# Cross-attention with output projection, residual and layer norm

A Trainium2 kernel in Tile, and a series of changes to it. Each change is traced through the code, then its result is given.

The kernel processes 64 tiles of 128 rows in pairs: query projection, scores against 77 keys, softmax in each of 16 heads, value product, output projection, residual and layer norm. Projections use float32r high and low parts, and every matmul result passes through one of eight PSUM banks handed out by `bank`. Softmax lives in three rotating `pbuf` buffers, which `maxima`, `exps`, `normalise` and `transp` visit on the vector, scalar, GpSimd and vector engines; DMAs then regroup the transposed blocks for `av`. Pairs 3 to 26 follow the word list `PAIR`, and the last tiles follow `JOINT` and `ORDER`, each word issuing one step. The framework inserts the semaphores from the accesses in the order in which the code makes them.

## The inputs

The reference program's inputs, by name, type and shape:

~~~text
x: float32 [4, 2048, 512]
ctx_1024: float32 [4, 77, 512]
mask_BxSxS2_bk1: bool [4, 2048, 77]
L0_xattn_wq: float32 [512, 512]
L0_xattn_wk: float32 [512, 512]
L0_xattn_wv: float32 [512, 512]
L0_xattn_wo: float32 [512, 512]
L0_xattn_gamma: float32 [512]
L0_xattn_beta: float32 [512]
~~~

## The kernel

This version passes the check below.

~~~python
import contextlib
from contextlib import ExitStack
import concourse.bass as bass
import concourse.tile as tile
from concourse import mybir
from concourse._compat import with_exitstack
F32 = mybir.dt.float32
F32R = mybir.dt.float32r
BF16 = mybir.dt.bfloat16
U8 = mybir.dt.uint8
AF = mybir.ActivationFunctionType
ALU = mybir.AluOpType
AX = mybir.AxisListType
PSUM = bass.MemoryType.PSUM
P = 128
D = 512
H = 16
HD = 32
NK = 77
TAIL_K = 19
NK2 = NK + TAIL_K
NP = H // 2
PW = 160
GH = 4
NG = H // GH
HEADS = [GH * g + j for j in range(GH) for g in range(NG)]
NC_D = D // P
BLK = 256
GRP = 2 * BLK
MASKED = -3.0e38
CEIL = 2.9e38
EPS = 1.0e-5
WARM = 8
NPB = 3
KSCALE = 1.0 / HD**0.5
LATE = 48
CUT = 27
JOIN = 6
HALVES = [slice(0, D // 2), slice(D // 2, D)]
PAIR = """
k-7 q4 S T1.30 D b-3.0 a-3.1 T0.1 b-3.1 T0.3 T1.11 i4 e0.1 T1.10 j4 T1.31 T0.2 O-6 g5 e1.11 O-5 L e0.3 f-7 T0.0 t-1
e0.2 T1.14 Q5 +-6 T1.3 +-5 x-4 e0.0 r0 B T1.1 e1.15 n0 Q6 x-3 s-6 e1.10 e1.1 w-7 e1.14 V-2 e1.3 s-5 q5 k-8 f-8 P-1
t0 w-8 r1 a-2.0 n1
"""
JOINT = """ a24.1 b24.0 b24.1 """
ORDER = """
S54 T54.3 i31 e54.3 T54.0 O49 q58 e54.0 k47 T54.2 T54.1 +49 t53 S55 T55.0 T55.1 Q59 f47 x50 x52 T55.3 e54.2 T55.2
e54.1 j31 r54 n54 O48 q59 s49 P26.9s +48 S56 e55.0 P26.4s e55.2 e55.1 e55.3 T56.1 T56.0 P26.6g P26.0s V25 T56.2 x51
r55 a25.0 a25.1 t54 e56.1 S57 e56.2 T56.3 T57.2 Q62 P26.2g P26.8s n55 e56.3 T57.1 Q60 t55 u49 b25.0 e56.0 P26.3g Q63
e57.1 p49 e57.2 T57.3 T57.0 r56 w47 s48 b25.1 P26.5s x59 e57.3 x53 S58 P26.10s P26.7g P27.7g q62 e57.0 k46 n56 q60
P27.0s q63 u48 p48 T58.1 T58.2 P26.1s P27.1s P26.11s T58.3 e58.1 r57 t56 P27.11s n57 Q61 P27.6s f46 e58.2 T58.0 V26
q61 a26.1 t57 a26.0 x55 f48 e58.0 S59 P27.2s T59.2 P27.5s e58.3 T59.3 e59.3 P27.3s P28.4g P27.8s T59.0 O51 b26.0
P28.11g T59.1 P27.9s +51 P28.6g r58 e59.2 P28.5g O50 P27.10s b26.1 s51 e59.1 P27.4s n58 S60 Y0 u51 +50 P28.0s x57
e59.0 P28.7g P28.10s V27 T60.0 T60.1 a27.0 T60.2 a27.1 T60.3 e60.1 r59 t58 w46 P28.3s P28.9s S61 n59 O52 P28.1s
e60.3 b27.0 s50 T61.0 T61.3 t59 f49 u50 e61.0 e61.3 T61.2 b27.1 T61.1 O53 P28.8s P29.1g P29.9g e61.2 O54 S62 +52
e61.1 +53 s52 x54 r61 P28.2s V28 +54 P29.7g e60.2 x62 T62.1 T62.2 O55 p50 n61 e60.0 T62.3 x56 P29.4s r60 n60 T62.0
t61 v51 M0 P29.8s a28.0 a28.1 b28.1 b28.0 f50 t60 +55 O57 e62.2 P29.6s e62.1 P29.5s P29.10s +57 P30.6g P29.3s
P29.11s k51 P29.2s P29.0s P30.10s P30.1s e62.0 e62.3 u52 v52 S63 V29 P30.2s T63.0 P30.9s P30.5g s53 P30.7g P30.11a
s55 T63.1 r62 a29.1 P30.4s T63.3 P30.0s e63.0 P30.3s n62 b29.1 T63.2 O56 a29.0 b29.0 e63.1 I54 u53 e63.3 P30.8s s57
h63.0 y55 t62 +56 f51 O59 u55 e63.2 x58 O58 x60 k52 m63.0 y54 V30 h63.1 m63.1 I56 U62.7s U62.6s +59 J56 a30.1 u56
U62.4s U62.8s R63.0 U62.9s x61 U62.11s s59 y57 a30.0 u57 +58 u59 b30.1 b30.0 U62.5s z57 R63.1 y53 J54 R63.3 U62.1s
U62.0a R63.2 w48 E63.0a f52 w51 s58 U62.10s O60 U62.3s +60 w50 O61 U62.2a w52 y58 X63 M1 z53 E63.1a v56 v59 s60 z55
+61 y60 E63.2a u54 W62 u58 k56 E63.3a w49 w57 u60 z54 k59 c62 w54 I61 J61 W63 f56 z58 c63 d62 y61 w53 z60 w55 u61
f59 O62 w56 d63 z61 +62 s62 y62 w58 w61 w59 O63 u62 s63 z62 w60 y63 u63 w62 z63 w63
"""
@with_exitstack
def xattn_layernorm(
    ctx: ExitStack,
    tc: tile.TileContext,
    x: bass.AP,
    xT: bass.AP,
    xT0: bass.AP,
    ctxT: bass.AP,
    mask: bass.AP,
    wq: bass.AP,
    wk: bass.AP,
    wv: bass.AP,
    wo: bass.AP,
    gamma: bass.AP,
    beta: bass.AP,
    out: bass.AP,
):
    nc = tc.nc
    NB = mask.shape[0]
    TPB = mask.shape[2]
    NT = NB * TPB
    NBLK = NT // 2
    ctx.enter_context(tc.manual_schedule())
    const = ctx.enter_context(tc.tile_pool(name="const", bufs=1))
    sb = ctx.enter_context(tc.tile_pool(name="sb", bufs=2))
    ps = ctx.enter_context(tc.tile_pool(name="ps", bufs=8, space=PSUM))
    ring, kept, rows, summed = [], set(), {}, set()
    held = {}
    def bank(name):
        while len(ring) % 8 in kept:
            ring.append(ring[-8])
        ring.append(ring[-8] if kept else ps.tile([P, 512], F32, tag="mm", name=name))
        return ring[-1]
    def keep(k):
        rows[k] = bank(f"row_{k}")
        kept.add((len(ring) - 1) % 8)
        nc.scalar.copy(rows[k], (gam, bet)[k])
    const.tile([P, 96], F32, name="pad")
    wqh = const.tile([P, NC_D, D], F32R, name="wqh")
    wql = const.tile([P, NC_D, D], F32R, name="wql")
    woh = const.tile([P, NC_D, D], F32R, name="woh")
    wol = const.tile([P, NC_D, D], F32R, name="wol")
    kct = const.tile([P, NG, NB, NK2], F32, name="kct")
    vsb = const.tile([NK2, NB, D], F32, name="vsb")
    gam = const.tile([P, D], F32, name="gam")
    bet = const.tile([P, D], F32, name="bet")
    small = const.tile([P, 128], F32, name="small")
    ident = const.tile([P, D // 2], F32, name="ident")
    warm = ident.bitcast(BF16)
    ident = ident[:, :P]
    unit = ident.bitcast(F32R)
    mhalf, mneg, gates, meps = small[:, 0:2], small[:, 2:4], small[:, 4:5], small[:, 5:7]
    mcol = small[:, None, 7:8]
    last_st = small[:, 8:20].rearrange("p (n s) -> p n s", n=2)
    pbuf = [const.tile([P, NP, PW], F32, name=f"pbuf{i}") for i in range(NPB)]
    vm = small[:NK2, 64:128].rearrange("p (a r) -> p a r", a=2)
    stage_a = sb.tile([P, 2, NC_D, D], F32, tag="PT", name="stage_a")
    stage_b = sb.tile([P, 2, NC_D, D], F32, tag="PT", name="stage_b")
    ctx_f = sb.tile([P, NC_D, NB, NK2], F32, tag="B0", bufs=1, name="ctx_f")
    ctx_h = sb.tile([P, NC_D, NB, P], F32R, tag="B1", bufs=1, name="ctx_h")
    wvh = [sb.tile([P, D], F32R, tag="o", bufs=8, name=f"wvh{c}") for c in range(NC_D)]
    wv2 = [sb.tile([P, 2, D], F32R, tag=t, name=f"wvl{t}") for t in ("AH", "AL")]
    wvl = [wv2[c // 2][:, c % 2] for c in range(NC_D)]
    ctx_2 = [sb.tile([P, 2, NB, P], F32R, tag=t, name=f"ctx_l{t}") for t in ("AH", "AL")]
    ctx_s = [[ctx_h[:, c], ctx_2[c // 2][:, c % 2]] for c in range(NC_D)]
    def wview(w, c):
        return w[c * P : (c + 1) * P, :]
    def split(hi, lo, src):
        nc.scalar.copy(hi, src)
        nc.vector.tensor_tensor(lo, src, hi.bitcast(F32), ALU.subtract)
    def slot(h):
        g, j = divmod(h, GH)
        return 2 * (NG * (j // 2) + g) + j % 2
    def keys_of(h):
        return slice(TAIL_K, NK2) if h % 2 == 0 else slice(0, NK)
    fx, gx, qd, qp, bat, pts = {}, {}, {}, {}, {}, {}
    scs, nmax, sums, bts, at, pas = {}, {}, {}, {}, {}, {}
    od, pos, mvs, rns, vd, ris, ends, flips = {}, {}, {}, {}, {}, {}, {}, {}
    def load_xT(g, c):
        fx[g, c] = sb.tile([P, 2, GRP], F32, tag="xtf", name=f"xtf_{g}_{c}")
        nc.sync.dma_start(fx[g, c], xT[g, :, c : c + 2])
    def cast_xT(g, c):
        if g not in gx:
            gx[g] = [sb.tile([P, NC_D, GRP], F32R, tag=t, name=f"{t}_{g}") for t in ("xth", "xtl")]
        nc.scalar.copy(gx[g][0][:, c : c + 2], fx[g, c])
    def split_xT(g, c):
        h, l = (a[:, c : c + 2] for a in gx[g])
        nc.gpsimd.tensor_tensor(l, fx.pop((g, c)), h.bitcast(F32), ALU.subtract)
    def q_rows(pq, m, g, rs):
        h, l = gx[g]
        n = 0
        for c in range(NC_D):
            for w, r in ((wqh, h), (wqh, l), (wql, h)):
                wc = w[:, c, m * P : (m + 1) * P]
                if n == 6 and m % 2 and g > JOIN // 4 + 1:
                    for cols in HALVES:
                        nc.tensor.matmul(pq[:, cols], wc, r[:, c, cols], start=False, stop=False)
                else:
                    nc.tensor.matmul(pq, wc, r[:, c, rs], start=(n == 0), stop=(n == 11))
                n += 1
    def q_visit(g, m):
        if g not in qd:
            qd[g] = sb.tile([P, NG, GRP], F32, tag="q", name=f"q_{g}")
        pq = qp[g, m] = bank(f"pq_{g}_{m}")
        if g:
            q_rows(pq, m, g, slice(0, GRP))
        else:
            for i in range(2):
                q_rows(pq[:, i * BLK : (i + 1) * BLK], m + i, 0, slice(BLK, GRP))
    def q_evac(g, m):
        pq = qp.pop((g, m))
        if g:
            nc.vector.tensor_copy(qd[g][:, m, :], pq)
        else:
            nc.vector.tensor_copy(qd[0][:, m : m + 2, BLK:], pq.rearrange("p (m r) -> p m r", m=2))
    def keys_part(pks, m, cs):
        for c in cs:
            n = 0
            for w, i in ((woh, 0), (woh, 1), (wol, 0)):
                nc.tensor.matmul(
                    pks[m][:, : NB * (NK + 1)],
                    w[:, c, m * P : (m + 1) * P],
                    ctx_s[c][i][:, :, : NK + 1],
                    start=(c == 0 and n == 0),
                    stop=(c == NC_D - 1 and n == 2),
                )
                n += 1
    def keys_evac(pks, m):
        for i, eng in ((m, nc.scalar), (m + 1, nc.vector)):
            pk = pks[i][:, : NB * (NK + 1)].rearrange("p (b k) -> p b k", b=NB)[:, :, :NK]
            for dst, src in ((kct[:, i, :, TAIL_K:], pk), (kct[:, i, :, :TAIL_K], pk[:, :, NK - TAIL_K :])):
                if eng is nc.scalar:
                    eng.activation(dst, src, AF.Copy, scale=KSCALE)
                else:
                    eng.tensor_scalar(dst, src, KSCALE, None, ALU.mult)
    def value_rows():
        vi = sb.tile([NK2, 2, 32], F32, tag="o", bufs=8, name="vi")
        for q0 in range(0, NK2, 32):
            for a, (z0, z1) in enumerate(((NK, NK2), (NK - TAIL_K, NK))):
                nc.vector.memset(vi[q0 : q0 + 32, a], 1.0)
                lo, hi = max(z0, q0), min(z1, q0 + 32)
                if lo < hi:
                    nc.vector.memset(vi[q0 : q0 + 32, a, lo - q0 : hi - q0], 0.0)
        nc.vector.transpose(vm, vi)
    def deal_last():
        for a in (ctx_h, *ctx_2):
            dealt = a[:, :, NB - 1, :NK2].rearrange("p c (r k) -> p c r k", k=32)
            nc.scalar.copy(a[:, :, : NB - 1, NK2:], dealt.bitcast(F32))
    def values(r):
        pv = bank(f"pv_{r}")
        n = 0
        for c in range(NC_D):
            for i, v in ((0, wvh), (0, wvl), (1, wvh)):
                nc.tensor.matmul(pv, ctx_s[c][i][:, r, :], v[c], start=(n == 0), stop=(n == 11))
                n += 1
        vd[r] = pv
    def values_evac(r):
        pv = vd.pop(r)
        for b, p0, k0, n in ((r, 0, 0, NK2), (NB - 1, NK2, 32 * r, 32)):
            src, dst = (a.rearrange("p (q a d) -> p q a d", a=2, d=HD) for a in (pv[p0 : p0 + n], vsb[k0 : k0 + n, b]))
            rows_of = vm[k0 : k0 + n, :, 0][:, None, :, None].to_broadcast((n, NP, 2, HD))
            nc.vector.tensor_tensor(dst, src, rows_of, ALU.mult)
    def load_wv():
        for c in range(NC_D):
            nc.sync.dma_start(stage_b[:, 0, c], wview(wv, c))
            nc.gpsimd.dma_start(wvh[c], wview(wv, c))
    def gate(src):
        nc.gpsimd.tensor_copy(gates, src)
    def split_wv():
        for c in range(NC_D):
            nc.vector.tensor_tensor(wvl[c], stage_b[:, 0, c], wvh[c].bitcast(F32), ALU.subtract)
    def load_wo():
        for c in range(NC_D):
            nc.sync.dma_start(stage_b[:, 1, c], wview(wo, c))
        nc.gpsimd.dma_start(woh, wo.rearrange("(c p) e -> p c e", p=P))
        nc.sync.dma_start(gam, gamma.to_broadcast((P, D)))
        nc.sync.dma_start(bet, beta.to_broadcast((P, D)))
    def split_wo(c):
        nc.gpsimd.tensor_tensor(wol[:, c], stage_b[:, 1, c], woh[:, c].bitcast(F32), ALU.subtract)
    def load_mask(b):
        m8 = sb.tile([P, TPB, NK2], U8, tag="m8", bufs=1, name=f"m8_{b}")
        nc.sync.dma_start(m8, mask[b])
        mb = sb.tile([P, TPB, NK2], BF16, tag="mb", name=f"mb_{b}")
        bat[b] = (mb, m8)
    def mask_bias(b, ts=slice(0, TPB)):
        mb, m8 = bat[b]
        nc.vector.tensor_scalar(mb[:, ts], m8[:, ts], MASKED, None, ALU.mult)
    def mask_quarter(b, i):
        mb, m8 = bat[b]
        ts = slice(i * TPB // 4, (i + 1) * TPB // 4)
        nc.vector.tensor_tensor(mb[:, ts], m8[:, ts], mcol.to_broadcast((P, TPB // 4, NK2)), ALU.mult)
    def scores(t):
        nmax[t] = sb.tile([P, H], F32, tag="nm", bufs=3, name=f"nm_{t}")
        sums[t] = sb.tile([P, H], F32, tag="sum", bufs=3, name=f"sum_{t}")
        sc = [bank(f"sc_{t}_{j}") for j in range(GH)]
        scs[t] = {(g, j): sc[j][:, g * NK : (g + 1) * NK] for g in range(NG) for j in range(GH)}
        for g in range(NG):
            for half in range(0, P, P // 2):
                for j in range(GH):
                    score(t, g, j, half, P // 2)
    def score(t, g, j, r0, n):
        q = slice(HD * j, HD * (j + 1))
        at = (t % 4) * P + r0
        nc.tensor.matmul(
            scs[t][g, j][r0 : r0 + n],
            qd[t // 4][q, g, at : at + n],
            kct[q, g, t // TPB, keys_of(j)],
            start=True,
            stop=True,
        )
    def scores_pair(b):
        for t in (2 * b, 2 * b + 1):
            nmax[t] = sb.tile([P, H], F32, tag="nm", bufs=3, name=f"nm_{t}")
            sums[t] = sb.tile([P, H], F32, tag="sum", bufs=3, name=f"sum_{t}")
            scs[t] = {}
        own = [bank(f"sc_{b}_{j}") for j in range(GH)]
        both = [bank(f"sc_{b}_{j}") for j in ("e", "f")]
        units = []
        for j in range(GH):
            mine = [(2 * b, g) for g in range(NG)] + [(2 * b + 1, g) for g in range(NG)]
            for i, (t, g) in enumerate(mine):
                bk, at = (own[j], i) if i < 6 else (both[j // 2], 2 * (j % 2) + i - 6)
                scs[t][g, j] = bk[:, at * NK : (at + 1) * NK]
            units.append(mine[6:] + mine[:6] if j % 2 == 0 else mine)
        for i in range(6):
            for half in range(0, P, P // 2):
                for j in range(GH):
                    score(*units[j][i], j, half, P // 2)
        held[b] = units
    def scores_rest(b):
        units = held.pop(b)
        for i in (6, 7):
            for js in ((0, 2), (3, 1)):
                for half in range(0, P, P // 2):
                    for j in js:
                        score(*units[j][i], j, half, P // 2)
    def maxima(t, lo, hi):
        pb = pbuf[t % NPB]
        mb = bat[t // TPB][0]
        nm = nmax[t]
        for h in HEADS[lo:hi]:
            g, j = divmod(h, GH)
            i = slot(h)
            nc.vector.tensor_tensor_reduce(
                pb[:, i // 2, (i % 2) * NK : (i % 2 + 1) * NK],
                scs[t][g, j],
                mb[:, t % TPB, keys_of(h)],
                -1.0,
                CEIL,
                ALU.add,
                ALU.min,
                accum_out=nm[:, i : i + 1],
            )
    def exps(t, lo, hi):
        pb = pbuf[t % NPB]
        for i in map(slot, HEADS[lo:hi]):
            p = pb[:, i // 2, (i % 2) * NK : (i % 2 + 1) * NK]
            nc.scalar.activation(
                p, p, AF.Exp, bias=nmax[t][:, i : i + 1], scale=-1.0, accum_out=sums[t][:, i : i + 1]
            )
    def recip(t):
        ris[t] = sb.tile([P, H], F32, tag="ri", bufs=3, name=f"ri_{t}")
        nc.vector.reciprocal(ris[t], sums[t])
    def normalise(t):
        pv = pbuf[t % NPB][:, :, : 2 * NK].rearrange("p q (a k) -> p q a k", a=2)
        rv = ris[t].rearrange("p (q a) -> p q a", a=2)[:, :, :, None]
        nc.gpsimd.tensor_tensor(pv, pv, rv.to_broadcast((P, NP, 2, NK)), ALU.mult)
    def half_view(ap, r):
        return ap[:, r * H // 2 : (r + 1) * H // 2]
    def recip_half(t, r):
        if t not in ris:
            ris[t] = sb.tile([P, H], F32, tag="ri", bufs=3, name=f"ri_{t}")
        nc.vector.reciprocal(half_view(ris[t], r), half_view(sums[t], r))
    def normalise_half(t, r):
        pv = pbuf[t % NPB][:, r * NG : (r + 1) * NG, : 2 * NK].rearrange("p q (a k) -> p q a k", a=2)
        rv = half_view(ris[t], r).rearrange("p (q a) -> p q a", a=2)[:, :, :, None]
        nc.gpsimd.tensor_tensor(pv, pv, rv.to_broadcast((P, NG, 2, NK)), ALU.mult)
    def transp(t):
        b, tt = divmod(t, 2)
        if b not in bts:
            bts[b] = sb.tile([P, 5, 2 * NP * 32], F32, tag=f"B{b % 2}", bufs=1, name=f"B_{b}")
        if b < NBLK - 1:
            bt = bts[b].rearrange("p c (q t r) -> p c q t r", q=NP, t=2)[:, :, :, tt, :]
        else:
            bt = bts[b].rearrange("p c (t q r) -> p c q t r", q=NP, t=2)[:, :, :, tt, :]
        nc.vector.transpose(
            bt.rearrange("p c q r -> p q c r"),
            pbuf[t % NPB].rearrange("p q (c r) -> p q c r", c=5),
        )
    def regroup_part(b, n, queue, cols=slice(0, 2 * NP * 32)):
        if b not in pts:
            pts[b] = sb.tile([P, 4, 2, 2 * NP * 32], F32, tag="PT", name=f"PT_{b}")
        c, i = divmod(n, 4)
        bt = bts[b][32 * i : 32 * i + 32, :, cols]
        src = bt[:, 2:3].to_broadcast((32, 2, cols.stop - cols.start)) if c == 2 else bt[:, c : c + 4 : 3]
        queue.dma_start(pts[b][32 * c : 32 * c + 32, i, :, cols], src)
    def regroup(b):
        for n in range(12):
            regroup_part(b, n, nc.sync)
    def regroup_tile(t, n, queue):
        tt = t % 2
        regroup_part(t // 2, n, queue, slice(tt * NP * 32, (tt + 1) * NP * 32))
    def flip(t, i):
        pr = flips[t, i] = bank(f"pr_{t}_{i}")
        for k in range(GH):
            q, a = divmod(GH * i + k, 2)
            nc.tensor.transpose(pr[:NK, k * P : (k + 1) * P], pbuf[t % NPB][:, q, a * NK : (a + 1) * NK], ident)
    def flipped(t):
        b, tt = divmod(t, 2)
        if b not in pts:
            pts[b] = sb.tile([P, 4, 2, 2 * NP * 32], F32, tag="PT", name=f"PT_{b}")
        return pts[b].rearrange("p i a (t x r) -> p (i a) t x r", t=2, r=P)[:NK, :, tt]
    def flip_evac(t, i, copy):
        rows_of = flips[t, i][:NK].rearrange("p (q a r) -> p q a r", q=2, a=2)
        copy(flipped(t)[:, 2 * i : 2 * i + 2], rows_of)
    def av(b):
        pt = pts[b].rearrange("p i a (q t r) -> p i a q t r", q=NP, t=2)
        for i in range(2):
            pas[b, i] = bank(f"pa_{b}_{i}")
        for g in range(NG):
            for j in range(GH):
                h = g * GH + j
                nc.tensor.matmul(
                    pas[b, g // 2][HD * j : HD * (j + 1), (g % 2) * BLK : (g % 2 + 1) * BLK],
                    vsb[:, 2 * b // TPB, HD * h : HD * (h + 1)],
                    pt[:NK2, :, h % 2, slot(h) // 2].rearrange("p i t r -> p t i r"),
                    start=True,
                    stop=True,
                )
    def av_flipped(t):
        b, tt = divmod(t, 2)
        pas[b, tt] = bank(f"pa_{b}_{tt}")
        turned = spare(NG - 1)[:NK]
        for g in range(NG):
            for j in range(GH):
                h = g * GH + j
                nc.tensor.matmul(
                    pas[b, tt][HD * j : HD * (j + 1), g * P : (g + 1) * P],
                    (turned if h % 2 else vsb[:NK, NB - 1])[:, HD * h : HD * (h + 1)],
                    flipped(t)[:, slot(h) // 2, slot(h) % 2],
                    start=True,
                    stop=True,
                )
    def av_tile(t):
        if (t, 0) in flips:
            av_flipped(t)
            return
        b, tt = divmod(t, 2)
        pt = pts[b].rearrange("p i a (t q r) -> p i a t q r", q=NP, t=2)
        pas[b, tt] = bank(f"pa_{b}_{tt}")
        for g in range(NG):
            for j in range(GH):
                h = g * GH + j
                nc.tensor.matmul(
                    pas[b, tt][HD * j : HD * (j + 1), g * P : (g + 1) * P],
                    vsb[:, t // TPB, HD * h : HD * (h + 1)],
                    pt[:NK2, :, h % 2, tt, slot(h) // 2],
                    start=True,
                    stop=True,
                )
    def at_part(b, k, i, by_tile):
        if by_tile:
            return at[b][k][:, :, i * P : (i + 1) * P], pas[b, i].rearrange("p (m r) -> p m r", m=NG)
        return at[b][k][:, 2 * i : 2 * i + 2], pas[b, i].rearrange("p (m r) -> p m r", m=2)
    def av_hi(b, i, by_tile=False):
        if b not in at:
            at[b] = [sb.tile([P, NG, BLK], F32R, tag=t, name=f"{t}_{b}") for t in ("AH", "AL")]
        nc.scalar.copy(*at_part(b, 0, i, by_tile))
    def av_lo(b, i, by_tile=False):
        hv, pv = at_part(b, 0, i, by_tile)
        nc.vector.tensor_tensor(at_part(b, 1, i, by_tile)[0], pv, hv.bitcast(F32), ALU.subtract)
    def place(t):
        if t < NT - 8:
            od[t] = sb.tile([P, D], F32, tag="o", bufs=8, name=f"o_{t}")
        elif t < NT - 4:
            if 0 not in ends:
                ends[0] = sb.tile([P, NC_D, GRP], F32R, tag="xth", name="o_end").bitcast(F32)
            od[t] = ends[0][:, t % 4]
        else:
            if t // 2 not in ends:
                ends[t // 2] = sb.tile([P, 2, GRP], F32, tag="xtf", name=f"o_end_{t}")
            od[t] = ends[t // 2][:, t % 2]
    def load_x(t):
        place(t)
        nc.sync.dma_start(od[t], x[t * P : (t + 1) * P, :])
    def resid(t):
        pos[t] = bank(f"po_{t}")
        if t < NT - 4:
            nc.tensor.matmul(pos[t], ident, od[t], start=True, stop=False)
            return
        place(t)
        for c in range(NC_D):
            for n, part in enumerate(gx[t // 4]):
                rows_t = part[:, c, t % 4 * P : (t % 4 + 1) * P]
                nc.tensor.matmul(pos[t][:, c * P : (c + 1) * P], rows_t, unit, start=(c == 0 and n == 0), stop=False)
    def o_proj(t):
        b, tt = divmod(t, 2)
        rs = slice(tt * P, tt * P + P)
        ah, al = at[b]
        first = t not in pos
        if first:
            pos[t] = bank(f"po_{t}")
        prods = [(n == 2, c, a, w) for c in range(NC_D) for n, (a, w) in enumerate(((ah, woh), (ah, wol), (al, woh)))]
        if t >= 2 * CUT:
            prods.sort(key=lambda p: p[0])
        halves = [slice(0, D)] if t < NT - 1 else HALVES
        for cols in halves:
            for n, (_, c, a, w) in enumerate(prods):
                go = first and n == 0 and cols.start == 0
                done = n == 11 and cols.stop == D
                nc.tensor.matmul(pos[t][:, cols], a[:, c, rs], w[:, c, cols], start=go, stop=done)
    def residual(t):
        nc.vector.tensor_tensor(od[t], pos.pop(t), od[t], ALU.add)
    def moments(t):
        b, tt = divmod(t, 2)
        st = sb.tile([P, 6], F32, tag="st", bufs=3, name=f"st_{t}")
        nc.vector.bn_stats(st, od[t])
        if tt == 0:
            mvs[b] = sb.tile([P, 2, 2], F32, tag="mv", bufs=3, name=f"mv_{b}")
            rns[b] = sb.tile([P, 2, 2], F32, tag="rn", bufs=3, name=f"rn_{b}")
        mv, rn = mvs[b], rns[b]
        nc.vector.bn_aggr(mv[:, tt, :], st)
        if tt == 1:
            nc.gpsimd.tensor_tensor(rn[:, 0, :], mv[:, :, 1], meps, ALU.add)
            nc.gpsimd.tensor_tensor(rn[:, 0, :], rn[:, 0, :], mhalf, ALU.pow)
            nc.gpsimd.tensor_tensor(rn[:, 1, :], mv[:, :, 0], rn[:, 0, :], ALU.mult)
            nc.gpsimd.tensor_tensor(rn[:, 1, :], rn[:, 1, :], mneg, ALU.mult)
    def scale(t):
        o = od[t]
        tt = t % 2
        rn = rns[t // 2]
        nc.scalar.activation(o, o, AF.Identity, bias=rn[:, 1, tt : tt + 1], scale=rn[:, 0, tt : tt + 1])
    def affine(t):
        o = od[t]
        nc.gpsimd.tensor_tensor(o, o, gam, ALU.mult)
        nc.gpsimd.tensor_tensor(o, o, bet, ALU.add)
    def store(t):
        nc.sync.dma_start(out[t * P : (t + 1) * P, :], od.pop(t))
    def moments_one(t):
        if t < NT - 1:
            st = sb.tile([P, 6], F32, tag="st", bufs=3, name=f"st_{t}")
            nc.vector.bn_stats(st, pos.get(t, od[t]))
        else:
            st = last_st
            for n, cols in enumerate(HALVES):
                nc.vector.bn_stats(st[:, n], pos.get(t, od[t])[:, cols])
        mvs[t, 1] = sb.tile([P, 4], F32, tag="mvt", bufs=64 - LATE, name=f"mvt_{t}")
        nc.vector.bn_aggr(mvs[t, 1][:, :2], st)
    def spare(i):
        if "spare" not in ends:
            ends["spare"] = sb.tile([P, NG, GRP], F32, tag="q", name="spare")
        return ends["spare"][:, i]
    def turn_values():
        v = spare(NG - 1)
        nc.sync.dma_start(v[:TAIL_K], vsb[NK:, NB - 1])
        nc.sync.dma_start(v[TAIL_K:NK], vsb[: NK - TAIL_K, NB - 1])
    def act_mean(t):
        mvs[t, 1] = sb.tile([P, 4], F32, tag="mvt", bufs=64 - LATE, name=f"mvt_{t}")
        nc.scalar.activation(
            spare(t % (NG - 1)), pos.get(t, od[t]), AF.Identity, scale=1.0 / D, accum_out=mvs[t, 1][:, 0:1]
        )
    def act_squares(t):
        mv = mvs[t, 1]
        nc.scalar.activation(
            spare(t % (NG - 1)), pos.get(t, od[t]), AF.Square, bias=mv[:, 0:1], scale=-1.0, accum_out=mv[:, 1:2]
        )
        summed.add(t)
    def rsqrt_one(t):
        mv = mvs[t, 1]
        if t in summed:
            nc.gpsimd.tensor_scalar(mv[:, 2:3], mv[:, 1:2], 1.0 / D, meps[:, :1], ALU.mult, ALU.add)
        else:
            nc.gpsimd.tensor_tensor(mv[:, 2:3], mv[:, 1:2], meps[:, :1], ALU.add)
        nc.gpsimd.tensor_tensor(mv[:, 2:3], mv[:, 2:3], mhalf[:, :1], ALU.pow)
    def bias_one(t):
        mv = mvs[t, 1]
        nc.gpsimd.tensor_tensor(mv[:, 3:4], mv[:, 0:1], mv[:, 2:3], ALU.mult)
        nc.gpsimd.tensor_tensor(mv[:, 3:4], mv[:, 3:4], mneg[:, :1], ALU.mult)
    def scale_one(t):
        mv = mvs[t, 1]
        nc.scalar.activation(od[t], pos.pop(t, od[t]), AF.Identity, bias=mv[:, 3:4], scale=mv[:, 2:3])
    def pool_scale(t):
        mv = mvs[t, 1]
        nc.gpsimd.tensor_scalar(od[t], od[t], mv[:, 0:1], mv[:, 2:3], ALU.subtract, ALU.mult)
    def stretch(t):
        nc.scalar.activation(od[t], od[t], AF.Identity, scale=mvs[t, 1][:, 2:3])
    def shift(t):
        nc.gpsimd.tensor_tensor(od[t], od[t], bet, ALU.add)
    def centre(t):
        row = gam if t in pos else rows.get(0, gam)
        nc.vector.scalar_tensor_tensor(od[t], pos.pop(t, od[t]), mvs[t, 1][:, 0:1], row, ALU.subtract, ALU.mult)
    def finish_last(t):
        for cols, queue in zip(HALVES, (nc.sync, nc.scalar)):
            o = od[t][:, cols]
            nc.vector.scalar_tensor_tensor(o, o, mvs[t, 1][:, 2:3], rows.get(1, bet)[:, cols], ALU.mult, ALU.add)
            queue.dma_start(out[t * P : (t + 1) * P, cols], o)
    def finish(t):
        nc.vector.scalar_tensor_tensor(od[t], od[t], mvs[t, 1][:, 2:3], rows.get(1, bet), ALU.mult, ALU.add)
    nc.gpsimd.memset(ident[:, : P // 2], 0.0)
    nc.gpsimd.memset(mhalf, -0.5)
    nc.gpsimd.memset(mneg, -1.0)
    nc.gpsimd.memset(meps, EPS)
    nc.gpsimd.memset(mcol, MASKED)
    for pb in pbuf:
        nc.gpsimd.memset(pb[:, :, 2 * NK :], 0.0)
    pw = bank("pw")
    for i in range(WARM):
        nc.tensor.matmul(pw, warm[:, :P], warm[:, None, :P].to_broadcast((P, 4, P)), start=True, stop=True)
    for i in range(18):
        nc.tensor.matmul(pw[:, :32], warm[:, :P], warm[:, :32], start=True, stop=True)
    for c in range(0, NC_D, 2):
        fx[0, c] = sb.tile([P, 2, GRP], F32, tag="xtf", name=f"xtf_0_{c}")
    gx[0] = [sb.tile([P, NC_D, GRP], F32R, tag=t, name=f"{t}_0") for t in ("xth", "xtl")]
    qd[0] = sb.tile([P, NG, GRP], F32, tag="q", name="q_0")
    x0h, x0l = (a[:, :, :BLK] for a in gx[0])
    f0 = {c: fx[0, c].rearrange("p c r -> p (c r)").rearrange("p (h c r) -> p h c r", h=2, c=2) for c in (0, 2)}
    for c in range(0, NC_D, 2):
        nc.sync.dma_start(f0[c][:, 0], xT0[0, :, c : c + 2])
        (nc.sync if c else nc.scalar).dma_start(stage_a[:, 0, c], wview(wq, c))
        nc.sync.dma_start(stage_a[:, 0, c + 1], wview(wq, c + 1))
    for c in range(NC_D):
        if c % 2 == 0:
            nc.sync.dma_start(ctx_f[:, c : c + 2], ctxT[:, c : c + 2])
        nc.sync.dma_start(stage_a[:, 1, c], wview(wk, c))
    load_mask(0)
    for c in range(0, NC_D, 2):
        nc.sync.dma_start(f0[c][:, 1], xT0[1, :, c : c + 2])
    value_rows()
    pq0 = [bank(f"pq_0_{m}") for m in range(NG)]
    for c in range(NC_D):
        if c == 0:
            nc.vector.tensor_copy(wqh[:, 0], stage_a[:, 0, 0])
        split(x0h[:, c], x0l[:, c], f0[c // 2 * 2][:, 0, c % 2])
        if c == 0:
            nc.vector.tensor_tensor(wql[:, 0], stage_a[:, 0, 0], wqh[:, 0].bitcast(F32), ALU.subtract)
        else:
            split(wqh[:, c], wql[:, c], stage_a[:, 0, c])
        for n, (w, r) in enumerate(((wqh, x0h), (wqh, x0l), (wql, x0h))):
            for m in range(NG):
                nc.tensor.matmul(
                    pq0[m][:, :BLK],
                    w[:, c, m * P : (m + 1) * P],
                    r[:, c, :],
                    start=(c == 0 and n == 0),
                    stop=(c == NC_D - 1 and n == 2),
                )
    for c in range(NC_D):
        split(ctx_s[c][0][:, :, :NK2], ctx_s[c][1][:, :, :NK2], ctx_f[:, c])
        split(woh[:, c], wol[:, c], stage_a[:, 1, c])
    for m in range(0, NG, 2):
        nc.scalar.copy(qd[0][:, m, :BLK], pq0[m][:, :BLK])
        nc.vector.tensor_copy(qd[0][:, m + 1, :BLK], pq0[m + 1][:, :BLK])
    pks = [bank(f"pk_{m}") for m in range(NG)]
    for c in range(NC_D):
        for m in range(NG):
            keys_part(pks, m, (c,))
    for c in range(0, NC_D, 2):
        split(*(a[:, c : c + 2, BLK:] for a in gx[0]), f0[c][:, 1])
    deal_last()
    q_visit(0, 0)
    mask_bias(0, slice(0, TPB // 2))
    gate(stage_a[:, 1, NC_D - 1, D - 1 :])
    load_wv()
    for m in range(0, NG, 2):
        keys_evac(pks, m)
    for c in range(0, NC_D, 2):
        fx[1, c] = stage_a[:, 0, c : c + 2]
        nc.sync.dma_start(fx[1, c], xT[1, :, c : c + 2])
    for c in range(0, NC_D, 2):
        load_xT(2, c)
    NGRP = NT // 4
    early = {0: [(0, 2)], 1: [(1, 0), (1, 1)], 2: [(1, 2), (1, 3)], 3: [], 4: [(2, 0), (2, 1)]}
    casts = {0: [(1, 0), (1, 2)], 2: [(2, 0), (2, 2)]}
    def visits(u):
        return early[u] if u in early else [divmod(u + 5, 4)] * (u + 5 < 4 * NGRP)
    def pieces(u):
        return casts.get(u) or [((u + 8) // 4, u % 4)] * (u + 8 < 4 * NGRP)
    evac = [(0, 0)]
    for u in range(0, JOIN, 2):
        n = u // 2
        m, k = divmod(u, TPB)
        for q in pieces(u + 2):
            if u >= 4:
                load_xT(*q)
        for t in (u - 4, u - 3):
            if t >= 0:
                load_x(t)
        scores(u)
        maxima(u, 0, H // 2)
        if u == 2:
            recip(1)
            normalise(1)
            split_wo(0)
            split_wo(1)
        for q in evac:
            q_evac(*q)
        maxima(u, H // 2, H)
        for q in pieces(u):
            cast_xT(*q)
        exps(u, 0, H)
        for q in pieces(u):
            split_xT(*q)
        if u == 0:
            mask_bias(0, slice(TPB // 2, TPB))
        if u >= 6:
            o_proj(u - 6)
        for v in {2: (0,)}.get(u, ()):
            values(v)
        for q in visits(u):
            q_visit(*q)
        if u >= 6:
            residual(u - 6)
            moments(u - 6)
        if u == 2:
            load_xT(*pieces(4)[0])
        if u == 2:
            transp(0)
        if u:
            transp(u - 1)
            regroup(n - 1)
        if u == 2:
            values_evac(0)
        if u == 4:
            values_evac(2)
        if u >= 8:
            scale(u - 8)
            scale(u - 7)
        if u >= 8:
            affine(u - 8)
        if u != 2:
            for q in visits(u):
                q_evac(*q)
        if u == 0:
            load_wo()
            nc.gpsimd.memset(ident, 0.0)
            nc.gpsimd.affine_select(unit, unit, [[-1, P]], ALU.not_equal, 1.0, base=0, channel_multiplier=1)
        if k == TPB - 6 and m + 1 < NB:
            load_mask(m + 1)
        if k == TPB - 4 and m + 1 < NB:
            mask_bias(m + 1)
        if u:
            recip(u)
        if u >= 4:
            av(n - 2)
            av_hi(n - 2, 0)
            av_hi(n - 2, 1)
        scores(u + 1)
        maxima(u + 1, 0, H // 4)
        if u >= 4:
            av_lo(n - 2, 0)
        maxima(u + 1, H // 4, H // 2)
        if u >= 4:
            av_lo(n - 2, 1)
        maxima(u + 1, H // 2, H)
        if u == 0:
            split_wv()
            recip(0)
        if u == 2:
            for q in visits(u):
                q_evac(*q)
        normalise(u)
        for c in {2: (2, 3)}.get(u, ()):
            split_wo(c)
        if u >= 8:
            affine(u - 7)
        exps(u + 1, 0, H // 4)
        exps(u + 1, H // 4, H)
        if u >= 5:
            o_proj(u - 5)
        if u >= 5:
            residual(u - 5)
        if u >= 4:
            transp(u)
        if u == 2:
            values(1)
            values_evac(1)
            values(2)
        evac = visits(u + 1)
        for q in evac:
            q_visit(*q)
        if u >= 5:
            moments(u - 5)
        if u:
            recip(u + 1)
            normalise(u + 1)
        if u == 2:
            transp(2)
        if u >= 8:
            store(u - 8)
            store(u - 7)
    tile_ops = {
        "S": scores, "r": recip, "n": normalise, "t": transp, "W": av_tile, "x": load_x, "X": resid, "O": o_proj,
        "+": residual, "u": rsqrt_one, "y": centre, "z": finish, "k": scale, "f": affine, "w": store,
        "v": bias_one, "K": stretch, "G": shift, "p": pool_scale, "I": act_mean, "J": act_squares, "M": keep,
    }
    tile_parts = {"T": maxima, "e": exps}
    visits = {"Q": q_visit, "q": q_evac}
    inputs = {"g": load_xT, "i": cast_xT, "j": split_xT}
    q4, by = H // 4, {"s": nc.sync, "a": nc.scalar, "g": nc.gpsimd}
    def do(op, k, part=0, queue="s"):
        if op == "k" and k >= LATE:
            scale_one(k)
        elif op == "z" and k == NT - 1:
            finish_last(k)
        elif op == "w" and k == NT - 1:
            od.pop(k)
        elif op in tile_ops:
            tile_ops[op](k)
        elif op in tile_parts:
            lo, size = (q4 * part, q4) if part < 10 else (2 * part - 20, 2) if part < 20 else (part - 20, 1)
            tile_parts[op](k, lo, lo + size)
        elif op == "s":
            (moments_one if k >= LATE else moments)(k)
        elif op in "hm":
            (recip_half if op == "h" else normalise_half)(k, part)
        elif op in visits:
            visits[op](*divmod(k, 4))
        elif op in inputs:
            inputs[op](k // 2, k % 2 * 2)
        elif op == "P":
            regroup_part(k, part, by[queue])
        elif op == "U":
            regroup_tile(k, part, by[queue])
        elif op == "R":
            flip(k, part)
        elif op == "E":
            flip_evac(k, part, nc.vector.tensor_copy if queue == "v" else nc.scalar.copy)
        elif op == "Y":
            turn_values()
        elif op == "V":
            av(k)
        elif op in "ab":
            (av_hi if op == "a" else av_lo)(k, part)
        else:
            (av_hi if op == "c" else av_lo)(k // 2, k % 2, True)
    def read(word):
        op, (k, part) = word[0], (word[1:] + ".").split(".")[:2]
        queue = part[-1:] if part[-1:].isalpha() else ""
        return op, int(k or 0), int(part[: len(part) - len(queue)] or 0), queue or "s"
    def pair(n):
        u = 2 * n
        words = PAIR.split()
        if n == JOIN // 2:
            words.remove("O-6")
            words.insert(words.index("D"), "O-6")
        for word in words:
            op, k, part, queue = read(word)
            if op == "S":
                scores_pair(n)
            elif op == "D":
                scores_rest(n)
            elif op in "LB":
                m, at = divmod(u, TPB)
                if m + 1 < NB and op == "L" and at == TPB - 10:
                    load_mask(m + 1)
                elif m + 1 < NB and op == "B" and at >= TPB - 8:
                    mask_quarter(m + 1, (at - TPB + 8) // 2)
            elif op == "P" and "." not in word:
                regroup(n + k)
            elif op in "Qq":
                if op == "Q" or divmod(2 * n + k, 4) in qp:
                    do(op, 2 * n + k)
            elif op in "gij":
                do(op, n + k)
            elif op in "PVab":
                if op in "PV" or n + k > JOIN // 2 - 3:
                    do(op, n + k, part, queue)
            elif u + k >= 0:
                do(op, u + k, part, queue)
    for n in range(JOIN // 2, CUT):
        pair(n)
    for word in (JOINT + ORDER).split():
        do(*read(word))
def kernel(
    x,
    ctx_1024,
    mask_BxSxS2_bk1,
    L0_xattn_wq,
    L0_xattn_wk,
    L0_xattn_wv,
    L0_xattn_wo,
    L0_xattn_gamma,
    L0_xattn_beta,
):
    import numpy as np
    import concourse.bacc as bacc
    from concourse.bass_utils import run_bass_kernel_spmd
    x = np.asarray(x)
    c = np.asarray(ctx_1024)
    mk = np.asarray(mask_BxSxS2_bk1)
    B, S, Dm = x.shape
    N = B * S
    xf = np.ascontiguousarray(x.reshape(N, Dm))
    arrays = {
        "x": xf,
        "xT": np.ascontiguousarray(xf.reshape(N // GRP, GRP, Dm // P, P).transpose(0, 3, 2, 1)),
        "xT0": np.ascontiguousarray(xf[:GRP].reshape(2, BLK, Dm // P, P).transpose(0, 3, 2, 1)),
        "ctxT": np.ascontiguousarray(
            np.concatenate([c, c[:, NK - TAIL_K :]], 1).reshape(B, NK2, Dm // P, P).transpose(3, 2, 0, 1)
        ),
        "mask": np.ascontiguousarray(
            np.concatenate([mk[..., NK - TAIL_K :], mk], -1).reshape(B, S // P, P, NK2).transpose(0, 2, 1, 3)
        ),
        "wq": np.ascontiguousarray(L0_xattn_wq),
        "wk": np.ascontiguousarray(L0_xattn_wk),
        "wv": np.ascontiguousarray(L0_xattn_wv),
        "wo": np.ascontiguousarray(L0_xattn_wo),
        "gamma": np.ascontiguousarray(L0_xattn_gamma).reshape(1, Dm),
        "beta": np.ascontiguousarray(L0_xattn_beta).reshape(1, Dm),
    }
    nc = bacc.Bacc("TRN2", target_bir_lowering=False, num_devices=1, dynamic_dma_scratch_size=8192)
    args = [
        nc.dram_tensor(n, a.shape, mybir.dt.from_np(a.dtype), kind="ExternalInput").ap() for n, a in arrays.items()
    ]
    o = nc.dram_tensor("out", (N, Dm), F32, kind="ExternalOutput").ap()
    with tile.TileContext(nc, schedule_with_timeline_sim=True) as tc:
        xattn_layernorm(tc, *args, o)
    r = run_bass_kernel_spmd(nc, [arrays], core_ids=[0])
    return r.results[0]["out"].reshape(B, S, Dm)
~~~

## The check

Each version is built for the chip and then run in the instruction-level simulator with its race detector on. The run must end, and the outputs must be finite and agree with the reference within bounds. A version can fail by a data race (a PSUM bank conflict among them), a semaphore race, a deadlock, NaN or inf, wrong values, a read of memory that it has not written, or a refusal by the build. The simulator fills memory that was never written with NaN and refuses most reads of bytes that still belong to an earlier tile. Tile gives a tile its slot at its first write; tiles of one tag take their slots in the order in which the code first writes them, while other ready work may be reordered; a deadlock over slots is found when the kernel is built.

## Change 1, to the kernel above

~~~diff
--- before.py
+++ after.py
@@ -44,24 +44,25 @@
 """
 JOINT = """ a24.1 b24.0 b24.1 """
 ORDER = """
-S54 T54.3 i31 e54.3 T54.0 O49 q58 e54.0 k47 T54.2 T54.1 +49 t53 S55 T55.0 T55.1 Q59 f47 x50 x52 T55.3 e54.2 T55.2
-e54.1 j31 r54 n54 O48 q59 s49 P26.9s +48 S56 e55.0 P26.4s e55.2 e55.1 e55.3 T56.1 T56.0 P26.6g P26.0s V25 T56.2 x51
-r55 a25.0 a25.1 t54 e56.1 S57 e56.2 T56.3 T57.2 Q62 P26.2g P26.8s n55 e56.3 T57.1 Q60 t55 u49 b25.0 e56.0 P26.3g Q63
-e57.1 p49 e57.2 T57.3 T57.0 r56 w47 s48 b25.1 P26.5s x59 e57.3 x53 S58 P26.10s P26.7g P27.7g q62 e57.0 k46 n56 q60
-P27.0s q63 u48 p48 T58.1 T58.2 P26.1s P27.1s P26.11s T58.3 e58.1 r57 t56 P27.11s n57 Q61 P27.6s f46 e58.2 T58.0 V26
-q61 a26.1 t57 a26.0 x55 f48 e58.0 S59 P27.2s T59.2 P27.5s e58.3 T59.3 e59.3 P27.3s P28.4g P27.8s T59.0 O51 b26.0
-P28.11g T59.1 P27.9s +51 P28.6g r58 e59.2 P28.5g O50 P27.10s b26.1 s51 e59.1 P27.4s n58 S60 Y0 u51 +50 P28.0s x57
-e59.0 P28.7g P28.10s V27 T60.0 T60.1 a27.0 T60.2 a27.1 T60.3 e60.1 r59 t58 w46 P28.3s P28.9s S61 n59 O52 P28.1s
-e60.3 b27.0 s50 T61.0 T61.3 t59 f49 u50 e61.0 e61.3 T61.2 b27.1 T61.1 O53 P28.8s P29.1g P29.9g e61.2 O54 S62 +52
-e61.1 +53 s52 x54 r61 P28.2s V28 +54 P29.7g e60.2 x62 T62.1 T62.2 O55 p50 n61 e60.0 T62.3 x56 P29.4s r60 n60 T62.0
-t61 v51 M0 P29.8s a28.0 a28.1 b28.1 b28.0 f50 t60 +55 O57 e62.2 P29.6s e62.1 P29.5s P29.10s +57 P30.6g P29.3s
-P29.11s k51 P29.2s P29.0s P30.10s P30.1s e62.0 e62.3 u52 v52 S63 V29 P30.2s T63.0 P30.9s P30.5g s53 P30.7g P30.11a
-s55 T63.1 r62 a29.1 P30.4s T63.3 P30.0s e63.0 P30.3s n62 b29.1 T63.2 O56 a29.0 b29.0 e63.1 I54 u53 e63.3 P30.8s s57
-h63.0 y55 t62 +56 f51 O59 u55 e63.2 x58 O58 x60 k52 m63.0 y54 V30 h63.1 m63.1 I56 U62.7s U62.6s +59 J56 a30.1 u56
-U62.4s U62.8s R63.0 U62.9s x61 U62.11s s59 y57 a30.0 u57 +58 u59 b30.1 b30.0 U62.5s z57 R63.1 y53 J54 R63.3 U62.1s
-U62.0a R63.2 w48 E63.0a f52 w51 s58 U62.10s O60 U62.3s +60 w50 O61 U62.2a w52 y58 X63 M1 z53 E63.1a v56 v59 s60 z55
-+61 y60 E63.2a u54 W62 u58 k56 E63.3a w49 w57 u60 z54 k59 c62 w54 I61 J61 W63 f56 z58 c63 d62 y61 w53 z60 w55 u61
-f59 O62 w56 d63 z61 +62 s62 y62 w58 w61 w59 O63 u62 s63 z62 w60 y63 u63 w62 z63 w63
+i31 O49 q58 k47 +49 t53 A27 T55.30 D27 T54.3 e54.3 T54.0 e54.0 T54.2 T54.1 T55.11 T55.10 T55.1 Q59 f47 x50 x52 T55.3
+e54.2 T55.31 T55.14 e54.1 j31 r54 n54 O48 q59 s49 P26.9s +48 e55.0 P26.4s e55.2 e55.1 e55.3 P26.6g P26.0s V25 x51 r55
+a25.0 a25.1 t54 A28 T57.30 D28 T56.1 T56.0 T56.2 e56.1 e56.2 T56.3 T57.31 T57.14 Q62 P26.2g P26.8s n55 e56.3 T57.1 Q60
+t55 u49 b25.0 e56.0 P26.3g Q63 e57.1 p49 e57.2 T57.3 T57.11 T57.10 r56 w47 s48 b25.1 P26.5s x59 e57.3 x53 P26.10s
+P26.7g P27.7g q62 e57.0 k46 n56 q60 P27.0s q63 u48 p48 P26.1s P27.1s P26.11s r57 t56 P27.11s n57 Q61 P27.6s f46 V26
+q61 a26.1 t57 a26.0 x55 f48 A29 T59.30 D29 T58.1 T58.2 T58.3 e58.1 e58.2 T58.0 e58.0 P27.2s T59.31 T59.14 P27.5s e58.3
+T59.3 e59.3 P27.3s P28.4g P27.8s T59.11 T59.10 O51 b26.0 P28.11g T59.1 P27.9s +51 P28.6g r58 e59.2 P28.5g O50 P27.10s
+b26.1 s51 e59.1 P27.4s n58 Y0 u51 +50 P28.0s x57 e59.0 P28.7g P28.10s V27 a27.0 a27.1 r59 t58 w46 P28.3s P28.9s A30
+T61.30 D30 T60.0 T60.1 T60.2 T60.3 e60.1 n59 O52 P28.1s e60.3 b27.0 s50 T61.11 T61.10 T61.3 t59 f49 u50 e61.0 e61.3
+T61.31 T61.14 b27.1 T61.1 O53 P28.8s P29.1g P29.9g e61.2 O54 S62 +52 e61.1 +53 s52 x54 r61 P28.2s V28 +54 P29.7g e60.2
+x62 T62.1 T62.2 O55 p50 n61 e60.0 T62.3 x56 P29.4s r60 n60 T62.0 t61 v51 M0 P29.8s a28.0 a28.1 b28.1 b28.0 f50 t60 +55
+O57 e62.2 P29.6s e62.1 P29.5s P29.10s +57 P30.6g P29.3s P29.11s k51 P29.2s P29.0s P30.10s P30.1s e62.0 e62.3 u52 v52
+S63 V29 P30.2s T63.0 P30.9s P30.5g s53 P30.7g P30.11a s55 T63.1 r62 a29.1 P30.4s T63.3 P30.0s e63.0 P30.3s n62 b29.1
+T63.2 O56 a29.0 b29.0 e63.1 I54 u53 e63.3 P30.8s s57 h63.0 y55 t62 +56 f51 O59 u55 e63.2 x58 O58 x60 k52 m63.0 y54 V30
+h63.1 m63.1 I56 U62.7s U62.6s +59 J56 a30.1 u56 U62.4s U62.8s R63.0 U62.9s x61 U62.11s s59 y57 a30.0 u57 +58 u59 b30.1
+b30.0 U62.5s z57 R63.1 y53 J54 R63.3 U62.1s U62.0a R63.2 w48 E63.0a f52 w51 s58 U62.10s O60 U62.3s +60 w50 O61 U62.2a
+w52 y58 X63 M1 z53 E63.1a v56 v59 s60 z55 +61 y60 E63.2a u54 W62 u58 k56 E63.3a w49 w57 u60 z54 k59 c62 w54 I61 J61
+W63 f56 z58 c63 d62 y61 w53 z60 w55 u61 f59 O62 w56 d63 z61 +62 s62 y62 w58 w61 w59 O63 u62 s63 z62 w60 y63 u63 w62
+z63 w63
 """
 @with_exitstack
 def xattn_layernorm(
@@ -757,6 +758,7 @@
         "S": scores, "r": recip, "n": normalise, "t": transp, "W": av_tile, "x": load_x, "X": resid, "O": o_proj,
         "+": residual, "u": rsqrt_one, "y": centre, "z": finish, "k": scale, "f": affine, "w": store,
         "v": bias_one, "K": stretch, "G": shift, "p": pool_scale, "I": act_mean, "J": act_squares, "M": keep,
+        "A": scores_pair, "D": scores_rest,
     }
     tile_parts = {"T": maxima, "e": exps}
     visits = {"Q": q_visit, "q": q_evac}
~~~

The change rewrites ORDER so that tiles 54 to 61 get their scores from scores_pair and scores_rest, through new "A" and "D" entries, with the maxima reordered. Two things are to be checked: whether the eight "mm" banks always let O52 get one while pair 30's six and pas[27] are live, and whether each T57, T59 and T61 write to pbuf follows the transp of that buffer's earlier tile.

`scores_pair` takes six banks, four in `own` and two in `both`. Before `A30`, tiles 58 and 59, `pas[26]` and the projections of tiles 50 and 51 have had their last readers, so only the two banks of `pas[27]` are live: eight in all. `O52` asks for a ninth. `T60.0` to `T60.3` free none, because each `own` bank also holds two heads of tile 61. The next vector word is `b27.0`, the last reader of `pas[27, 0]`. It needs `V27`, `a27.0` and an "AL" slot that `O51` and `O50` are done with, all ahead of `O52`. A bank therefore comes free without `O52`.

`pbuf[t % NPB]` with `NPB = 3` pairs tiles 54 and 57, 56 and 59, 58 and 61. In `ORDER`, `t54` stands before `A28 T57.30`, `t56` before `A29 T59.30`, and `t58` before `A30 T61.30`. Each `transp` is its buffer's last reader, so the tracked dependency holds each new write behind it. Even tiles hold too: `t55` precedes `T58.1`, and `t57` precedes `T60.0`.

Verdict: it passes the check.

Result: the version passed the check.

## Change 2, on top of change 1

This one passes the check and is taken as given; later changes start from it.

~~~diff
--- before.py
+++ after.py
@@ -37,6 +37,7 @@
 CUT = 27
 JOIN = 6
 HALVES = [slice(0, D // 2), slice(D // 2, D)]
+LAST = [slice(0, D - P), slice(D - P, D)]
 PAIR = """
 k-7 q4 S T1.30 D b-3.0 a-3.1 T0.1 b-3.1 T0.3 T1.11 i4 e0.1 T1.10 j4 T1.31 T0.2 O-6 g5 e1.11 O-5 L e0.3 f-7 T0.0 t-1
 e0.2 T1.14 Q5 +-6 T1.3 +-5 x-4 e0.0 r0 B T1.1 e1.15 n0 Q6 x-3 s-6 e1.10 e1.1 w-7 e1.14 V-2 e1.3 s-5 q5 k-8 f-8 P-1
@@ -508,7 +509,7 @@
             nc.vector.bn_stats(st, pos.get(t, od[t]))
         else:
             st = last_st
-            for n, cols in enumerate(HALVES):
+            for n, cols in enumerate(LAST):
                 nc.vector.bn_stats(st[:, n], pos.get(t, od[t])[:, cols])
         mvs[t, 1] = sb.tile([P, 4], F32, tag="mvt", bufs=64 - LATE, name=f"mvt_{t}")
         nc.vector.bn_aggr(mvs[t, 1][:, :2], st)
@@ -556,7 +557,7 @@
         row = gam if t in pos else rows.get(0, gam)
         nc.vector.scalar_tensor_tensor(od[t], pos.pop(t, od[t]), mvs[t, 1][:, 0:1], row, ALU.subtract, ALU.mult)
     def finish_last(t):
-        for cols, queue in zip(HALVES, (nc.sync, nc.scalar)):
+        for cols, queue in zip(LAST, (nc.sync, nc.scalar)):
             o = od[t][:, cols]
             nc.vector.scalar_tensor_tensor(o, o, mvs[t, 1][:, 2:3], rows.get(1, bet)[:, cols], ALU.mult, ALU.add)
             queue.dma_start(out[t * P : (t + 1) * P, cols], o)
~~~

## Change 3, on top of change 2

~~~diff
--- before.py
+++ after.py
@@ -470,7 +470,7 @@
         prods = [(n == 2, c, a, w) for c in range(NC_D) for n, (a, w) in enumerate(((ah, woh), (ah, wol), (al, woh)))]
         if t >= 2 * CUT:
             prods.sort(key=lambda p: p[0])
-        halves = [slice(0, D)] if t < NT - 1 else HALVES
+        halves = [slice(0, D)] if t < NT - 1 else LAST
         for cols in halves:
             for n, (_, c, a, w) in enumerate(prods):
                 go = first and n == 0 and cols.start == 0
~~~

The change makes o_proj compute the last tile in the 384- and 128-column pieces of LAST instead of HALVES. Two things are to be checked: whether both pieces accumulate all twelve products onto what resid left in pos[63], with no start flag clearing the bank between them, and whether each bn_stats in moments_one reads its columns only after their last matmul and without overlapping matmuls in that bank.

`X63` precedes `O63`, so tile 63 is already in `pos`, `first` is false, and `go` is false for all 24 matmuls. In `resid` only `c == 0 and n == 0` starts. The Trainium skill's page "PSUM — Partial Sum Buffer" says a starting matmul clears the written-bits of the whole bank on the 32-partition quadrants it writes, and that later ones without a start overwrite where a bit is clear and add where it is set. The other seven matmuls of `resid` therefore fill the remaining blocks and add the low parts, leaving all 512 bits set. `o_proj` then adds twelve products to columns 0–383 and twelve to 384–511. `M1`, `W62`, `W63` and `O62` take banks in between, too few for the ring of eight to return to this one.

`s63` stands after `O63`. The first `bn_stats` reads columns 0–383, the second 384–511, each exactly one piece. The framework serialises accesses by two engines to one bank of one tile, so both reads come after the last of the 24 matmuls. Matmuls complete in program order, so none is still writing the bank.

Verdict: it passes the check.

Result: the version passed the check.

## Change 4, on top of change 2

~~~diff
--- before.py
+++ after.py
@@ -45,15 +45,15 @@
 """
 JOINT = """ a24.1 b24.0 b24.1 """
 ORDER = """
-i31 O49 q58 k47 +49 t53 A27 T55.30 D27 T54.3 e54.3 T54.0 e54.0 T54.2 T54.1 T55.11 T55.10 T55.1 Q59 f47 x50 x52 T55.3
-e54.2 T55.31 T55.14 e54.1 j31 r54 n54 O48 q59 s49 P26.9s +48 e55.0 P26.4s e55.2 e55.1 e55.3 P26.6g P26.0s V25 x51 r55
-a25.0 a25.1 t54 A28 T57.30 D28 T56.1 T56.0 T56.2 e56.1 e56.2 T56.3 T57.31 T57.14 Q62 P26.2g P26.8s n55 e56.3 T57.1 Q60
-t55 u49 b25.0 e56.0 P26.3g Q63 e57.1 p49 e57.2 T57.3 T57.11 T57.10 r56 w47 s48 b25.1 P26.5s x59 e57.3 x53 P26.10s
-P26.7g P27.7g q62 e57.0 k46 n56 q60 P27.0s q63 u48 p48 P26.1s P27.1s P26.11s r57 t56 P27.11s n57 Q61 P27.6s f46 V26
-q61 a26.1 t57 a26.0 x55 f48 A29 T59.30 D29 T58.1 T58.2 T58.3 e58.1 e58.2 T58.0 e58.0 P27.2s T59.31 T59.14 P27.5s e58.3
+A27 T55.30 D27 T54.3 i31 e54.3 T54.0 O49 q58 e54.0 k47 T54.2 T54.1 +49 t53 T55.11 T55.10 T55.1 Q59 f47 x50 x52 T55.3
+e54.2 T55.31 T55.14 e54.1 j31 r54 n54 O48 q59 s49 P26.9s +48 A28 T57.30 D28 e55.0 P26.4s e55.2 e55.1 e55.3 T56.1 T56.0
+P26.6g P26.0s V25 T56.2 x51 r55 a25.0 a25.1 t54 e56.1 e56.2 T56.3 T57.31 T57.14 Q62 P26.2g P26.8s n55 e56.3 T57.1 Q60
+t55 u49 b25.0 e56.0 P26.3g Q63 e57.1 p49 e57.2 T57.3 T57.11 T57.10 r56 w47 s48 b25.1 P26.5s x59 e57.3 x53 A29 T59.30
+D29 P26.10s P26.7g P27.7g q62 e57.0 k46 n56 q60 P27.0s q63 u48 p48 T58.1 T58.2 P26.1s P27.1s P26.11s T58.3 e58.1 r57
+t56 P27.11s n57 Q61 P27.6s f46 e58.2 T58.0 V26 q61 a26.1 t57 a26.0 x55 f48 e58.0 P27.2s T59.31 T59.14 P27.5s e58.3
 T59.3 e59.3 P27.3s P28.4g P27.8s T59.11 T59.10 O51 b26.0 P28.11g T59.1 P27.9s +51 P28.6g r58 e59.2 P28.5g O50 P27.10s
-b26.1 s51 e59.1 P27.4s n58 Y0 u51 +50 P28.0s x57 e59.0 P28.7g P28.10s V27 a27.0 a27.1 r59 t58 w46 P28.3s P28.9s A30
-T61.30 D30 T60.0 T60.1 T60.2 T60.3 e60.1 n59 O52 P28.1s e60.3 b27.0 s50 T61.11 T61.10 T61.3 t59 f49 u50 e61.0 e61.3
+b26.1 s51 e59.1 P27.4s n58 A30 T61.30 D30 Y0 u51 +50 P28.0s x57 e59.0 P28.7g P28.10s V27 T60.0 T60.1 a27.0 T60.2 a27.1
+T60.3 e60.1 r59 t58 w46 P28.3s P28.9s n59 O52 P28.1s e60.3 b27.0 s50 T61.11 T61.10 T61.3 t59 f49 u50 e61.0 e61.3
 T61.31 T61.14 b27.1 T61.1 O53 P28.8s P29.1g P29.9g e61.2 O54 S62 +52 e61.1 +53 s52 x54 r61 P28.2s V28 +54 P29.7g e60.2
 x62 T62.1 T62.2 O55 p50 n61 e60.0 T62.3 x56 P29.4s r60 n60 T62.0 t61 v51 M0 P29.8s a28.0 a28.1 b28.1 b28.0 f50 t60 +55
 O57 e62.2 P29.6s e62.1 P29.5s P29.10s +57 P30.6g P29.3s P29.11s k51 P29.2s P29.0s P30.10s P30.1s e62.0 e62.3 u52 v52
@@ -470,7 +470,7 @@
         prods = [(n == 2, c, a, w) for c in range(NC_D) for n, (a, w) in enumerate(((ah, woh), (ah, wol), (al, woh)))]
         if t >= 2 * CUT:
             prods.sort(key=lambda p: p[0])
-        halves = [slice(0, D)] if t < NT - 1 else HALVES
+        halves = [slice(0, D)] if t < NT - 1 else LAST
         for cols in halves:
             for n, (_, c, a, w) in enumerate(prods):
                 go = first and n == 0 and cols.start == 0
@@ -539,6 +539,9 @@
         else:
             nc.gpsimd.tensor_tensor(mv[:, 2:3], mv[:, 1:2], meps[:, :1], ALU.add)
         nc.gpsimd.tensor_tensor(mv[:, 2:3], mv[:, 2:3], mhalf[:, :1], ALU.pow)
+    def rsqrt_vector(t):
+        mv = mvs[t, 1]
+        nc.vector.tensor_scalar(mv[:, 2:3], mv[:, 1:2], EPS, -0.5, ALU.add, ALU.pow)
     def bias_one(t):
         mv = mvs[t, 1]
         nc.gpsimd.tensor_tensor(mv[:, 3:4], mv[:, 0:1], mv[:, 2:3], ALU.mult)
~~~

The change moves A27 to A30 and their first maxima earlier in ORDER, cuts the last o_proj by LAST, and defines rsqrt_vector without calling it. Two things are to be checked: whether T57.30, T59.30 and T61.30 write pbuf only after t54, t56 and t58 have read it, and whether A29 can get six "mm" banks while q62, q60 and q63 are still to come.

`pbuf[t % NPB]` with `NPB = 3` gives tiles 54 and 57 one buffer. `ORDER` now has `n54`, then `A28 T57.30`, then `t54`. Part 30 is `HEADS[10]`, head 10. So `maxima` writes tile 57's negated, masked scores over that head after `normalise(54)` stored its probabilities and before `transp(54)` reads the buffer. The accesses are ordered as written, and the transpose carries the wrong values.

`MASKED` is -3.0e38 and the write scales by -1.0, so masked keys hold about 3.0e38. `av(27)` multiplies them by `vsb` and sums in fp32, which overflows. Head 10 is `g = 2`, `j = 2`, which lands in `pas[27, 1]`. `T59.30` precedes `t56`, and even `n56`, and `T61.30` precedes `t58`, but tiles 56 and 58 reach `V28` and `V29`, after `V27` on an engine whose matmuls run in order.

At `A29`, visits 62, 60 and 63 hold three banks, leaving five. The sixth, `own[2]`, waits for `q62`, which follows `T59.30`; of the six banks that word reads only `both[1]`, written earlier. No circle closes. The values of tile 54 are what break.

Verdict: it produces NaN or inf.

Result: the version produced NaN or inf.

~~~text
NonfiniteError: pa_27_1_8343 has 3712 nonfinite elements, 5.6640625%
~~~

## Change 5, on top of change 2

~~~diff
--- before.py
+++ after.py
@@ -470,7 +470,7 @@
         prods = [(n == 2, c, a, w) for c in range(NC_D) for n, (a, w) in enumerate(((ah, woh), (ah, wol), (al, woh)))]
         if t >= 2 * CUT:
             prods.sort(key=lambda p: p[0])
-        halves = [slice(0, D)] if t < NT - 1 else HALVES
+        halves = [slice(0, D)] if t < NT - 1 else LAST
         for cols in halves:
             for n, (_, c, a, w) in enumerate(prods):
                 go = first and n == 0 and cols.start == 0
@@ -539,6 +539,9 @@
         else:
             nc.gpsimd.tensor_tensor(mv[:, 2:3], mv[:, 1:2], meps[:, :1], ALU.add)
         nc.gpsimd.tensor_tensor(mv[:, 2:3], mv[:, 2:3], mhalf[:, :1], ALU.pow)
+    def rsqrt_vector(t):
+        mv = mvs[t, 1]
+        nc.vector.tensor_scalar(mv[:, 2:3], mv[:, 1:2], EPS, -0.5, ALU.add, ALU.pow)
     def bias_one(t):
         mv = mvs[t, 1]
         nc.gpsimd.tensor_tensor(mv[:, 3:4], mv[:, 0:1], mv[:, 2:3], ALU.mult)
@@ -759,7 +762,7 @@
         "S": scores, "r": recip, "n": normalise, "t": transp, "W": av_tile, "x": load_x, "X": resid, "O": o_proj,
         "+": residual, "u": rsqrt_one, "y": centre, "z": finish, "k": scale, "f": affine, "w": store,
         "v": bias_one, "K": stretch, "G": shift, "p": pool_scale, "I": act_mean, "J": act_squares, "M": keep,
-        "A": scores_pair, "D": scores_rest,
+        "A": scores_pair, "D": scores_rest, "H": rsqrt_vector,
     }
     tile_parts = {"T": maxima, "e": exps}
     visits = {"Q": q_visit, "q": q_evac}
~~~

The change cuts the last tile's o_proj by LAST and adds rsqrt_vector under a new "H" entry in tile_ops. Two things are to be checked: whether both LAST pieces accumulate every product onto the rows resid put in pos[63] before bn_stats reads them, and whether the "H" entry leaves the dispatch in do of every word in JOINT, ORDER and PAIR as it was.

`resid` runs at `X63` with one start, on its first matmul. By the Trainium skill's page "PSUM — Partial Sum Buffer" this clears the whole bank's written-bits, and the following seven matmuls overwrite their fresh blocks or add the low parts, so all 512 columns carry the residual and a set bit. At `O63` tile 63 is in `pos`, hence `first` and `go` are false throughout. Each piece of `LAST` runs all twelve entries of `prods`, giving 24 adding matmuls over 384 + 128 = 512 columns. `s63` follows `O63`, and its two reads touch the same bank, so the framework makes them wait for the last of these matmuls; they complete in order.

`read` takes `op` as `word[0]`, and `do` looks it up as an exact key. `JOINT`, `ORDER` and `PAIR` hold no word that begins with a capital `H`. The words `h63.0` and `h63.1` are lower case and still reach the branch `op in "hm"`. `rsqrt_vector` is therefore never entered, and `mv[:, 2:3]` of every late tile still comes from `rsqrt_one` through "u".

Verdict: it passes the check.

Result: the version passed the check.
